# Expert phase: deeper software pipeline for row loading, normalisation, transpose and the high/low split, with the first tiles and the loop bounds rearranged

A Trainium2 kernel in raw Bass, reviewed for correctness before it was run.

## The reference

~~~python
import numpy as np
import jax
import jax.numpy as jnp
def _softmax(x, axis=-1):
    return jax.nn.softmax(x, axis=axis)
def _gelu(x):
    return jax.nn.gelu(x, approximate=True)
def _silu(x):
    return jax.nn.silu(x)
def _sigmoid(x):
    return jax.nn.sigmoid(x)
def _layernorm(x, axis=-1, eps=1e-05):
    m = jnp.mean(x, axis=axis, keepdims=True)
    v = jnp.var(x, axis=axis, keepdims=True)
    return (x - m) / jnp.sqrt(v + eps)
def _scatter_add(tgt, idx, src, axis=0):
    return tgt.at[idx].add(src)
def _segment_sum(src, seg, n):
    return jax.ops.segment_sum(src, seg, n)
kernel_name = 'mk_adj_ffn_d1_adj_r2_2a3826'
def setup_inputs(seed: int=0):
    np.random.seed(seed)
    _w = jnp.asarray
    def _rec_inputs():
        import jax
        import jax.numpy as jnp
        _gk = jax.random.key(seed)
        x = -0.0002928 + 1 * jax.random.normal(jax.random.fold_in(_gk, 1), (64, 128, 128), jnp.float32)
        _a = jax.random.bernoulli(jax.random.fold_in(_gk, 2), 0.03125, (64, 128, 128))
        _a = jnp.logical_or(_a, jnp.swapaxes(_a, -1, -2))
        _a = jnp.logical_or(_a, jnp.eye(128, dtype=bool))
        adj = _a.astype(jnp.int32)
        return (x, adj)
    x, adj = _rec_inputs()
    def _L0_gnn_setup():
        import jax, jax.numpy as jnp
        import numpy as np
        key = jax.random.key(seed)
        k1, k2, k3, k4 = jax.random.split(key, 4)
        B, N, F, U = (8, 1024, 128, 128)
        x = jax.random.normal(k1, (B, N, F), dtype=jnp.float32)
        adj = jax.random.randint(k2, (B, N, N), 0, 2, dtype=jnp.int32)
        W_msg = jax.random.normal(k3, (F, U), dtype=jnp.float32) / np.sqrt(F)
        W_upd = jax.random.normal(k4, (F, U), dtype=jnp.float32) / np.sqrt(F)
        bias = jnp.zeros((U,), dtype=jnp.float32)
        return {'x': x, 'adj': adj, 'W_msg': W_msg, 'W_upd': W_upd, 'bias': bias}
    _L0_gnn_all = _L0_gnn_setup()
    _L0_gnn_in = {k: v for k, v in _L0_gnn_all.items() if k in ('W_msg', 'W_upd', 'bias')}
    del _L0_gnn_all
    def _L0_ffn_setup():
        import jax, jax.numpy as jnp
        import numpy as np
        TOP_K = 2
        LN_EPS = 1e-05
        key = jax.random.key(seed)
        ks = jax.random.split(key, 8)
        B, S, D, E, H = (16, 512, 128, 8, 512)
        x = jax.random.normal(ks[0], (B, S, D), dtype=jnp.float32)
        Wr = jax.random.normal(ks[1], (D, E), dtype=jnp.float32) * 0.1
        br = jnp.zeros((E,), dtype=jnp.float32)
        ln_g = jnp.ones((E, D), dtype=jnp.float32)
        ln_b = jnp.zeros((E, D), dtype=jnp.float32)
        W1 = jax.random.normal(ks[2], (E, D, H), dtype=jnp.float32) * (1.0 / np.sqrt(D))
        b1 = jnp.zeros((E, H), dtype=jnp.float32)
        W2 = jax.random.normal(ks[3], (E, H, D), dtype=jnp.float32) * (1.0 / np.sqrt(H))
        b2 = jnp.zeros((E, D), dtype=jnp.float32)
        return {'x': x, 'Wr': Wr, 'br': br, 'ln_g': ln_g, 'ln_b': ln_b, 'W1': W1, 'b1': b1, 'W2': W2, 'b2': b2}
    _L0_ffn_all = _L0_ffn_setup()
    _L0_ffn_in = {k: v for k, v in _L0_ffn_all.items() if k in ('Wr', 'br', 'ln_g', 'ln_b', 'W1', 'b1', 'W2', 'b2')}
    del _L0_ffn_all
    return {'x': x, 'adj': adj, 'L0_gnn_W_msg': _L0_gnn_in['W_msg'], 'L0_gnn_W_upd': _L0_gnn_in['W_upd'], 'L0_gnn_bias': _L0_gnn_in['bias'], 'L0_ffn_Wr': _L0_ffn_in['Wr'], 'L0_ffn_br': _L0_ffn_in['br'], 'L0_ffn_ln_g': _L0_ffn_in['ln_g'], 'L0_ffn_ln_b': _L0_ffn_in['ln_b'], 'L0_ffn_W1': _L0_ffn_in['W1'], 'L0_ffn_b1': _L0_ffn_in['b1'], 'L0_ffn_W2': _L0_ffn_in['W2'], 'L0_ffn_b2': _L0_ffn_in['b2']}
def reference(x, adj, L0_gnn_W_msg, L0_gnn_W_upd, L0_gnn_bias, L0_ffn_Wr, L0_ffn_br, L0_ffn_ln_g, L0_ffn_ln_b, L0_ffn_W1, L0_ffn_b1, L0_ffn_W2, L0_ffn_b2):
    import jax
    import jax.numpy as jnp
    def _L0_gnn_ref(x, adj, W_msg, W_upd, bias):
        import jax, jax.numpy as jnp
        import numpy as np
        a = adj.astype(x.dtype)
        h = jnp.einsum('bnf,fu->bnu', x, W_msg)
        msg_sum = jnp.einsum('bij,biu->bju', a, h)
        deg = jnp.sum(a, axis=1)
        messages = jnp.where(deg[..., None] > 0, msg_sum / jnp.maximum(deg, 1.0)[..., None], 0.0)
        out = jnp.einsum('bnf,fu->bnu', x, W_upd) + messages + bias
        return jax.nn.relu(out)
    def _L0_ffn_ref(x, Wr, br, ln_g, ln_b, W1, b1, W2, b2):
        import jax, jax.numpy as jnp
        import numpy as np
        TOP_K = 2
        LN_EPS = 1e-05
        B, S, D = x.shape
        N = B * S
        xt = x.reshape(N, D)
        logits = xt @ Wr + br
        probs = jax.nn.softmax(logits, axis=-1)
        top_p, top_idx = jax.lax.top_k(probs, TOP_K)
        weights = top_p / top_p.sum(axis=-1, keepdims=True)
        mu = xt.mean(axis=-1, keepdims=True)
        var = ((xt - mu) ** 2).mean(axis=-1, keepdims=True)
        xn = (xt - mu) * jax.lax.rsqrt(var + LN_EPS)
        xe = xn[None, :, :] * ln_g[:, None, :] + ln_b[:, None, :]
        h = jax.nn.gelu(jnp.einsum('end,edh->enh', xe, W1) + b1[:, None, :], approximate=False)
        y = jnp.einsum('enh,ehd->end', h, W2) + b2[:, None, :]
        y_tok = jnp.transpose(y, (1, 0, 2))
        sel = jnp.take_along_axis(y_tok, top_idx[:, :, None], axis=1)
        out = (weights[:, :, None] * sel).sum(axis=1)
        return out.reshape(B, S, D)
    x = x + _L0_gnn_ref(_layernorm(x, axis=-1), adj, L0_gnn_W_msg, L0_gnn_W_upd, L0_gnn_bias)
    x = x + _L0_ffn_ref(_layernorm(x, axis=-1), L0_ffn_Wr, L0_ffn_br, L0_ffn_ln_g, L0_ffn_ln_b, L0_ffn_W1, L0_ffn_b1, L0_ffn_W2, L0_ffn_b2)
    return x
_drawn_inputs = setup_inputs
def setup_inputs(seed=0):
    import zlib
    import numpy as np
    out = dict(_drawn_inputs(seed))
    spreads = {'L0_gnn_bias': (0.0, 0.1),
     'L0_ffn_br': (0.0, 0.1),
     'L0_ffn_ln_g': (1.0, 0.2),
     'L0_ffn_ln_b': (0.0, 0.1),
     'L0_ffn_b1': (0.0, 0.1),
     'L0_ffn_b2': (0.0, 0.1)}
    factors = {}
    for name, (base, spread) in spreads.items():
        noise = np.random.default_rng([zlib.crc32(name.encode()), seed]).standard_normal(out[name].shape)
        drawn = base * np.exp(spread * noise) if base else spread * noise
        out[name] = jnp.asarray(drawn.astype(out[name].dtype))
    for name, factor in factors.items():
        out[name] = (out[name] * factor).astype(out[name].dtype)
    return out
~~~

## The kernel before

This version passed the check below.

Parts that the change does not touch are left out, as marked.

~~~python
import numpy as np
import concourse.bass as bass
from concourse import mybir
from contextlib import ExitStack
F32, F16, BF16, I32 = mybir.dt.float32, mybir.dt.float16, mybir.dt.bfloat16, mybir.dt.int32
ALU = mybir.AluOpType
ACT = mybir.ActivationFunctionType
AX = mybir.AxisListType
P = 128
B, N, D = 64, 128, 128
E, H = 8, 512
C = H // P
TOKENS = B * N
EPS = 1e-5
G = 8
HG = G // 2
STEPS = B // G
PAIRS = [(a, b) for a in range(E) for b in range(a + 1, E)]
NP = len(PAIRS)
SEG = TOKENS + P
PAD_SEG = NP * SEG
TILES = TOKENS // P + NP - 1
MU, RS, WA, WB, TOK, ROW = D, D + 1, D + 2, D + 3, D + 4, D + 8
BIG = -3.0e38
class Done:
# ... lines 26 to 31 left out
    def wait(self, mark):
        self.engine.wait_ge(self.sem, mark)
    def rebase(self, base):
        self.base, self.n = base, 0
def moe_gnn(nc, x, adj, W_msg, W_upd, bias, Wr, br, ln_g, ln_b, W1, b1, W2, b2, out):
    ctx = ExitStack()
    with ctx:
        def sb(name, shape, dt):
            return ctx.enter_context(nc.sbuf_tensor(name, shape, dt))
        def sem(name):
            return ctx.enter_context(nc.semaphore(name))
        rows = nc.dram_tensor("rows", (PAD_SEG + P, ROW), F32, kind="Internal").ap()
# ... lines 44 to 63 left out
        w2f = sb("w2f", [P, E, C, D], F32)
        w1h = [sb(f"w1h{c}", [P, E, P], F16) for c in range(C)]
        w1l = [sb(f"w1l{c}", [P, E, P], F16) for c in range(C)]
        w2h = [sb(f"w2h{c}", [P, E, D], F16) for c in range(C)]
        w2l = [sb(f"w2l{c}", [P, E, D], F16) for c in range(C)]
        b1c = [sb(f"b1c{c}", [P, E], F32) for c in range(C)]
        small_rows = sb("small_rows", [2 * E + E * C, P], F32)
        small_cols = sb("small_cols", [P, 2 * E + E * C], F32)
        b2row = sb("b2row", [2, E, D], F32)
        b2sc = sb("b2sc", [2, E, D], F32)
        b2hi = sb("b2hi", [2, E, D], F16)
        b2t = sb("b2t", [P, E, D], F16)
        b2hi32 = sb("b2hi32", [2, E, D], F32)
        halfsel = sb("halfsel", [2, 1], F32)
        ones2 = sb("ones2", [P, P], F16)
        b1s = sb("b1s", [P, C, E], F32)
        gsc = sb("gsc", [P, E], F32)
# ... lines 81 to 84 left out
        X = sb("X", [P, 2, G, D], F32)
        ADJ = sb("ADJ", [P, 2, G, N], I32)
        AF = sb("AF", [P, G, N], F32)
        XN = sb("XN", [P, G, D], F32)
        XNT = sb("XNT", [P, 2, HG * P], F32)
        AGT = sb("AGT", [P, 2, HG * P], F32)
        U = sb("U", [P, 2, HG, D], F32)
        T = sb("T", [P, 2, HG, D], F32)
        SR = sb("SR", [P, 2, G, ROW], F32)
        XT = sb("XT", [P, G, D], F32)
        XTT = sb("XTT", [P, 2, HG * P], F32)
# ... lines 96 to 104 left out
        L = sb("L", [P, 4, G, E], F32)
        rt = sb("rt", [P, 20, G], F32)
        oh = sb("oh", [P, G, NP], BF16)
        pre = sb("pre", [P, G + 1, NP], BF16)
        rk = sb("rk", [P, G, NP], F32)
        pos = sb("pos", [P, 2, G], I32)
        cntf = sb("cntf", [P, NP], F32)
        cnti = sb("cnti", [P, NP], I32)
        ntf = sb("ntf", [P, NP], F32)
        inc = sb("inc", [P, 2, NP], F32)
        tw = sb("tw", [P, 4, NP], F32)
        fld = sb("fld", [P, 4], F32)
        experts = sb("experts", [1, P, 4], I32)
        tile_row = sb("tile_row", [1, P], I32)
        fill = sb("fill", [1, NP], I32)
        RA = sb("RA", [P, 4, ROW], F32)
        RC = sb("RC", [P, 4, ROW], F32)
        xs = sb("xs", [P, 2, D], F32)
        xh = sb("xh", [P, 2, P], F16)
        xl = sb("xl", [P, 2, P], F16)
        gl = sb("gl", [P, 4, H], F32)
        hh = sb("hh", [P, 4, H], F16)
        hl = sb("hl", [P, 4, H], F16)
        o = sb("o", [P, 4, D], F32)
        o1 = sb("o1", [P, 2, D], F32)
        bank = [ctx.enter_context(nc.psum_tensor(f"bank{i}", [P, 512], F32)) for i in range(8)]
        consts = sem("consts")
        gnn_w = sem("gnn_w")
        ffn_w = sem("ffn_w")
        x_in = [sem(f"x_in{i}") for i in range(2)]
        adj_in = [sem(f"adj_in{i}") for i in range(2)]
        dve = sem("dve_done")
        setup_pe = sem("setup_pe")
        amax_in = sem("amax_in")
        amax_out = sem("amax_out")
# ... lines 140 to 152 left out
        weights_ready = sem("weights_ready")
        ra_in = [sem(f"ra_in{i}") for i in range(4)]
        rc_in = [sem(f"rc_in{i}") for i in range(4)]
        xs_ready, xtb_done, xh_ready, xl_ready = sem("xs_ready"), sem("xtb_done"), sem("xh_ready"), sem("xl_ready")
        z_done, g_ready, h_ready, y_done = sem("z_done"), sem("g_ready"), sem("h_ready"), sem("y_done")
        o_ready = sem("o_ready")
        passed = sem("passed")
        stored = [sem(f"stored{i}") for i in range(4)]
        block = ctx.enter_context(nc.Block())
        N_GNN_W = 5 + HG
        N_FFN_W = 6
        def wait_alone(eng, semaphore, value):
            eng.wait_ge(semaphore, value)
            eng.sem_inc(passed, 1)
        def live(j, lag, n):
            return not isinstance(j, int) or 0 <= j - lag < n
        def late(j, k):
            return not isinstance(j, int) or j - k >= 0
        def stage_a(step):
            for j in range(STEPS + 2):
                step(j, j // 2, j % 2)
        B_FIRST = 4
        B_TURNS = (TILES - 3 - B_FIRST) // 4
        B_LAST = B_FIRST + 4 * B_TURNS
        def stage_b(eng, step, last, rebase=None):
            for t in range(B_FIRST):
                step(t, t // 4, t % 4)
            with eng.Fori(1, 1 + B_TURNS) as i:
                if rebase:
                    rebase(i)
                for k in range(4):
                    step(4 * i + k, i, k)
            if rebase:
                rebase(1 + B_TURNS)
            for t in range(B_LAST, last):
                step(t, t // 4, t % 4)
        def load_experts(eng, t, n):
            return nc.values_load_multi_w_load_instructions(
                experts[0:1, bass.ds(t, 1), 0:n].rearrange("o t f -> o (t f)"), engines=[eng.engine], min_val=0,
                max_val=E - 1, skip_runtime_bounds_check_because="an expert's index times 0 or 1")[1]
        @block.sync
        def _(sp):
            def load(j, jh, par):
                if not live(j, 0, STEPS):
                    return
                if late(j, 2):
                    wait_alone(sp, x2_ready, 2 * (j - 1))
                    wait_alone(sp, adj_f32, j - 1)
                sp.dma_start(X[:, par], x[bass.ds(j * G, G)].rearrange("g n f -> n g f"))\
                    .then_inc(x_in[par], 16)
                sp.dma_start(ADJ[:, par], adj[bass.ds(j * G, G)].rearrange("g n f -> n g f"))\
                    .then_inc(adj_in[par], 16)
            for j in range(STEPS):
                load(j, j // 2, j % 2)
            sp.wait_ge(consts, N_CONSTS)
            sp.dma_start(rows[PAD_SEG:PAD_SEG + P, :], padrow[:, :]).then_inc(padded, 16)
            sp.wait_ge(fill_ready, 1)
            with sp.Fori(0, NP) as i:
                at = sp.value_load(fill[0:1, bass.ds(i, 1)], min_val=0, max_val=PAD_SEG - P)
                sp.dma_start(rows[bass.ds(at, P), :], padrow[:, :]).then_inc(padded, 16)
            for par in range(2):
                sp.wait_ge(scattered[par], 16 * G * STEPS // 2)
            sp.wait_ge(padded, 16 * (NP + 1))
            sp.wait_ge(tab_ready, 6)
            def tile_loads(t, th, q):
                if live(t, 0, TILES):
                    at = sp.value_load(tile_row[0:1, bass.ds(t, 1)], min_val=0, max_val=PAD_SEG)
                    if late(t, 4):
                        wait_alone(sp, xs_ready, t - 3)
                    sp.dma_start(RA[:, q], rows[bass.ds(at, P), :]).then_inc(ra_in[q], 16)
                    if late(t, 4):
                        wait_alone(sp, o_ready, t - 3)
                        wait_alone(sp, stored[q], 16 * th)
                    sp.dma_start(RC[:, q], rows[bass.ds(at, P), :]).then_inc(rc_in[q], 16)
            stage_b(sp, tile_loads, TILES)
            for q in range(4):
                sp.wait_ge(stored[q], 16 * len(range(q, TILES, 4)))
        @block.gpsimd
        def _(pool):
            n = [0]
            def const(instruction):
                instruction.then_inc(consts, 1)
                n[0] += 1
            def settle():
                pool.wait_ge(consts, n[0])
            const(pool.memset(ident[:], 0.0))
            const(pool.memset(ones_f[:], 1.0))
            const(pool.memset(ones_row[:], 1.0))
            const(pool.memset(tri[:], 1.0))
            const(pool.memset(ones_b[:], 1.0))
# ... lines 243 to 254 left out
            const(pool.iota(rev[:], pattern=[[0, G], [-1, E]], base=E, channel_multiplier=0,
                            allow_small_or_imprecise_dtypes=True))
            off = 0
            for a in range(E - 1):
                k = E - 1 - a
                const(pool.iota(keys[:, :, off:off + k], pattern=[[0, G], [-1, k]],
                                base=E * (E - a) + E - (a + 1), channel_multiplier=0,
                                allow_small_or_imprecise_dtypes=True))
                const(pool.iota(exp_a[:, off:off + k], pattern=[[0, k]], base=a, channel_multiplier=0,
                                allow_small_or_imprecise_dtypes=True))
                const(pool.iota(exp_b[:, off:off + k], pattern=[[1, k]], base=a + 1, channel_multiplier=0,
                                allow_small_or_imprecise_dtypes=True))
                off += k
            const(pool.iota(rowb[:], pattern=[[0, G], [SEG, NP]], base=0, channel_multiplier=0,
                            allow_small_or_imprecise_dtypes=True))
            const(pool.iota(tcol[:], pattern=[[0, 1]], base=0, channel_multiplier=1,
                            allow_small_or_imprecise_dtypes=True))
            const(pool.iota(halfsel[:], pattern=[[0, 1]], base=0, channel_multiplier=1,
                            allow_small_or_imprecise_dtypes=True))
            const(pool.iota(tok[:], pattern=[[P, G]], base=0, channel_multiplier=1,
                            allow_small_or_imprecise_dtypes=True))
            const(pool.iota(padrow[:, TOK:TOK + 1].bitcast(I32), pattern=[[0, 1]], base=TOKENS,
                            channel_multiplier=0))
# ... lines 278 to 281 left out
            def step(j, jh, par):
                if live(j, 0, STEPS):
                    pool.wait_ge(ve1_ready, j + 1)
                    if late(j, 1):
                        pool.wait_ge(xn_ready, G * j)
                    pool.tensor_tensor(r1[:], ve1[:], nhalf[:, 0:G], ALU.pow).then_inc(r1_ready, 1)
                if live(j, 1, STEPS):
                    pool.wait_ge(ve2_ready, j)
                    if late(j, 2):
                        pool.wait_ge(xt_ready, (G + 1) * (j - 1))
                    pool.tensor_tensor(r2[:].rearrange("p a g -> p (a g)"), ve2[:].rearrange("p a g -> p (a g)"),
                                       nhalf[:], ALU.pow).then_inc(r2_ready, 1)
                if live(j, 2, STEPS):
                    wait_alone(pool, pos_ready, j - 1)
                    for g in range(G):
                        pool.indirect_dma_start(rows[:, :], bass.IndirectOffsetOnAxis(ap=pos[:, par, g:g + 1], axis=0),
                                                SR[:, par, g, :], None).then_inc(scattered[par], 16)
                    pool.wait_ge(scattered[par], 16 * G * jh)
                    pool.sem_inc(rows_free, 1)
            stage_a(step)
            def store(t, th, q):
                if live(t, 0, TILES):
                    wait_alone(pool, o_ready, t + 1)
                    pool.indirect_dma_start(
                        out[:, :], bass.IndirectOffsetOnAxis(ap=RC[:, q, TOK:TOK + 1].bitcast(I32), axis=0),
                        o[:, q, :], None, bounds_check=TOKENS - 1, oob_is_err=False).then_inc(stored[q], 16)
            stage_b(pool, store, TILES)
        @block.scalar
        def _(act):
# ... lines 311 to 324 left out
            def step(j, jh, par):
# ... lines 326 to 328 left out
                if live(j, 0, STEPS):
                    act.wait_ge(adj_in[par], 16 * (jh + 1))
                    if late(j, 1):
                        act.wait_ge(ta_done, 2 * j)
                    nc.scalar.activation(AF[:], ADJ[:, par], ACT.Copy).then_inc(adj_f32, 1)
                    for h in range(2):
                        act.wait_ge(ta_done, 2 * j + h + 1)
                        if late(j, 1):
                            act.wait_ge(s2_done, 2 * (j - 1) + h + 1)
                        nc.scalar.activation(XNT[:, h], bank[0][:], ACT.Copy).then_inc(xnt_ready, 1)
                        nc.scalar.activation(AGT[:, h], bank[1][:], ACT.Copy).then_inc(xnt_ready, 1)
                    for h in range(2):
                        act.wait_ge(s2_done, 2 * j + h + 1)
                        if late(j, 1):
                            act.wait_ge(msg_used, HG * (2 * (j - 1) + h + 1))
                        nc.scalar.activation(U[:, h].rearrange("p g d -> p (g d)"), bank[2][:], ACT.Copy)\
                            .then_inc(u_ready, 1)
                if live(j, 1, STEPS):
                    for h in range(2):
                        act.wait_ge(xt_done, 2 * (j - 1) + h + 1)
                        if late(j, 2):
                            act.wait_ge(lg_done, 2 * (j - 2) + h + 1)
                        nc.scalar.activation(XTT[:, h], bank[0][:], ACT.Copy).then_inc(xtt_ready, 1)
            stage_a(step)
            def tile(t, th, q):
                def high(t, q):
                    act.wait_ge(xtb_done, t + 1)
                    nc.scalar.activation(xh[:, q % 2], bank[6 + q % 2][:, 0:P], ACT.Copy).then_inc(xh_ready, 1)
                def gelu(t, q, k, ex):
                    u = 2 * t + k
                    z = 2 * (q % 2) + k
                    wait_alone(act, z_done, u + 1)
                    for c in range(C):
                        nc.scalar.activation(gl[:, z, c * P:(c + 1) * P], bank[z][:, c * P:(c + 1) * P], ACT.Gelu,
                                             bias=b1c[c][:, bass.ds(ex, 1)], scale=sc[:, 2:3])\
                            .then_inc(g_ready, 1)
                if isinstance(t, int) and t == 0:
                    act.wait_ge(weights_ready, 1)
                    act.wait_ge(tab_ready, 6)
                    high(t, q)
                if live(t, 0, TILES):
                    ex = load_experts(act, t, 2)
                    for c in range(C):
                        for k in range(2):
                            act.lower_ap(b1c[c][:, bass.ds(ex[k], 1)])
                    gelu(t, q, 0, ex[0])
                if live(t, -1, TILES):
                    high(t + 1, (q + 1) % 4)
                if live(t, 0, TILES):
                    gelu(t, q, 1, ex[1])
            stage_b(act, tile, TILES)
        @block.tensor
        def _(pe):
            mm = nc.tensor.matmul
            pe.wait_ge(consts, N_CONSTS)
            pe.wait_ge(ffn_w, 16 * N_FFN_W)
            ns = 2 * E + E * C
            nc.tensor.transpose(bank[7][:, 0:ns], small_rows[:, :], ident[0:ns, 0:ns]).then_inc(setup_pe, 1)
            pe.wait_ge(dve, 1)
            for e in range(E):
                for c in range(C):
                    mm(bank[6][:, c * E + e:c * E + e + 1], w1f[:, e, c * P:(c + 1) * P], small_cols[:, E + e:E + e + 1],
                       start=True, stop=True).then_inc(setup_pe, 1)
            pe.wait_ge(gnn_w, 16 * N_GNN_W)
            def step(j, jh, par):
                if live(j, 2, STEPS):
                    pe.wait_ge(oh_ready, j - 1)
                    if late(j, 3):
                        pe.wait_ge(pos_ready, j - 2)
                    mm(bank[7][:, 0:G * NP], tri[:], oh[:].rearrange("p g n -> p (g n)"), start=True, stop=False)
                    mm(bank[7][:, 0:G * NP], ones_b[:], pre[:, 0:G].rearrange("p g n -> p (g n)"), start=False,
                       stop=True).then_inc(rank_done, 1)
                if live(j, 0, STEPS):
                    for h in range(2):
                        pe.wait_ge(xn_ready, G * j + HG * (h + 1))
                        if h == 0:
                            pe.wait_ge(adj_f32, j + 1)
                            if late(j, 1):
                                pe.wait_ge(deg_used, j)
                            if late(j, 2):
                                pe.wait_ge(xtt_ready, 2 * (j - 1))
                        if h == 1 or late(j, 1):
                            pe.wait_ge(xnt_ready, 2 * (2 * j + h))
                        for g in range(HG):
                            gg = h * HG + g
                            nc.tensor.transpose(bank[0][:, g * P:(g + 1) * P], XN[:, gg, :], ident[:])
                            mm(bank[1][:, g * P:(g + 1) * P], XN[:, gg, :], AF[:, gg, :], start=True, stop=True)
                            last = mm(bank[5][:, gg:gg + 1], AF[:, gg, :], ones_f[:], start=True, stop=True)
                        last.then_inc(ta_done, 1)
                    for h in range(2):
                        pe.wait_ge(xnt_ready, 2 * (2 * j + h + 1))
                        if h == 1 or late(j, 1):
                            pe.wait_ge(u_ready, 2 * j + h)
                        if late(j, 1):
                            pe.wait_ge(msg_used, HG * (2 * (j - 1) + h + 1))
                        mm(bank[2][:], ones_row[:], bias_row[:].rearrange("o g d -> o (g d)"), start=True, stop=False)
                        for g in range(HG):
                            mm(bank[2][:, g * P:(g + 1) * P], XNT[:, h, g * P:(g + 1) * P], wupd[:], start=False,
                               stop=(g == HG - 1))
                        for g in range(HG):
                            last = mm(bank[3 + h][:, g * P:(g + 1) * P], AGT[:, h, g * P:(g + 1) * P], wmsg[:],
                                      start=True, stop=True)
                        last.then_inc(s2_done, 1)
                if live(j, 1, STEPS):
                    for h in range(2):
                        pe.wait_ge(xt_ready, (G + 1) * (j - 1) + HG * (h + 1))
                        if h == 0:
                            if live(j, 0, STEPS):
                                pe.wait_ge(xnt_ready, 2 * (2 * j + 2))
                            elif late(j, 2):
                                pe.wait_ge(xtt_ready, 2 * (j - 1))
                        else:
                            pe.wait_ge(xtt_ready, 2 * (j - 1) + 1)
                        for g in range(HG):
                            last = nc.tensor.transpose(bank[0][:, g * P:(g + 1) * P], XT[:, h * HG + g, :], ident[:])
                        last.then_inc(xt_done, 1)
                    for h in range(2):
                        pe.wait_ge(xtt_ready, 2 * (j - 1) + h + 1)
                        if late(j, 2):
                            pe.wait_ge(lg_used, j - 1)
                        for g in range(HG):
                            gg = h * HG + g
                            last = mm(bank[6][:, gg * E:(gg + 1) * E], XTT[:, h, g * P:(g + 1) * P], wr[:],
                                      start=True, stop=True)
                        last.then_inc(lg_done, 1)
            stage_a(step)
            pe.wait_ge(pos_ready, STEPS)
            mm(bank[7][:, 0:NP], ones_b[:], pre[:, 0], start=True, stop=True).then_inc(total_done, 1)
            pe.wait_ge(fld_ready, 1)
            for f in range(3):
                mm(bank[5][0:1, f * P:(f + 1) * P], fld[:, f:f + 1], ident[:], start=True, stop=True)\
                    .then_inc(fld_row, 1)
            pe.wait_ge(weights_ready, 1)
            pe.wait_ge(tab_ready, 6)
            def turn(t, q):
                pe.wait_ge(xs_ready, t + 1)
                nc.tensor.transpose(bank[6 + q % 2][:, 0:P], xs[:, q % 2, :], ident[:]).then_inc(xtb_done, 1)
            def up(t, q, k, ex):
                z = 2 * (q % 2) + k
                if k == 0:
                    pe.wait_ge(xl_ready, t + 1)
                for c in range(C):
                    zz = bank[z][:, c * P:(c + 1) * P]
                    wh = w1h[c][:, bass.ds(ex, 1), :]
                    mm(zz, wh, xh[:, q % 2], start=True, stop=False)
                    mm(zz, wh, xl[:, q % 2], start=False, stop=False)
                    last = mm(zz, w1l[c][:, bass.ds(ex, 1), :], xh[:, q % 2], start=False, stop=True)
                last.then_inc(z_done, 1)
            def down(t, q, k, ex):
                u, z = 2 * t + k, 2 * (q % 2) + k
                pe.wait_ge(h_ready, 2 * (u + 1))
                y = bank[4 + q % 2][:, k * D:(k + 1) * D]
                mm(y, ones2[:], b2t[:, bass.ds(ex, 1), :], start=True, stop=False)
                for c in range(C):
                    mm(y, hh[:, z, c * P:(c + 1) * P], w2h[c][:, bass.ds(ex, 1), :], start=False, stop=False)
                    mm(y, hh[:, z, c * P:(c + 1) * P], w2l[c][:, bass.ds(ex, 1), :], start=False, stop=False)
                    last = mm(y, hl[:, z, c * P:(c + 1) * P], w2h[c][:, bass.ds(ex, 1), :], start=False,
                              stop=(c == C - 1))
                last.then_inc(y_done, 1)
            def addresses_up(ex):
                for c in range(C):
                    for w in (w1h, w1l):
                        pe.lower_ap(w[c][:, bass.ds(ex, 1), :], for_matmul_weights=True)
            def addresses_down(ex):
                pe.lower_ap(b2t[:, bass.ds(ex, 1), :])
                for c in range(C):
                    for w in (w2h, w2l):
                        pe.lower_ap(w[c][:, bass.ds(ex, 1), :])
            def tile(t, th, q):
                if isinstance(t, int) and t == 0:
                    turn(t, q)
                ex = load_experts(pe, t, 4)
                if live(t, 0, TILES):
                    addresses_up(ex[0])
                    up(t, q, 0, ex[0])
                if live(t, -1, TILES):
                    turn(t + 1, (q + 1) % 4)
                if live(t, 1, TILES):
                    addresses_down(ex[2])
                    down(t - 1, (q + 3) % 4, 0, ex[2])
                if live(t, 0, TILES):
                    addresses_up(ex[1])
                    up(t, q, 1, ex[1])
                if live(t, 1, TILES):
                    addresses_down(ex[3])
                    down(t - 1, (q + 3) % 4, 1, ex[3])
            stage_b(pe, tile, TILES + 1)
        @block.vector
        def _(v):
            ts, tt, stt = nc.vector.tensor_scalar, nc.vector.tensor_tensor, nc.vector.scalar_tensor_tensor
            done = Done(v, dve)
            v.wait_ge(consts, N_CONSTS)
# ... lines 521 to 523 left out
            v.wait_ge(gnn_w, 16 * N_GNN_W)
            m = done(nc.vector.tensor_reduce(amw[:], w1f[:], AX.X, ALU.max, apply_absolute_value=True))
            done(nc.vector.tensor_reduce(amax[:, 1:2], w2f[:].rearrange("p e c d -> p (e c d)"), AX.X, ALU.max,
                                         apply_absolute_value=True))
            done(nc.vector.tensor_reduce(amax[0:2, 3:4], b2row[:].rearrange("p e d -> p (e d)"), AX.X, ALU.max,
                                         apply_absolute_value=True))
            v.wait_ge(setup_pe, 1 + E * C)
            m = done(tt(b1s[:], bank[6][:, 0:E * C].rearrange("p (c e) -> p c e", c=C),
                        small_cols[:, 2 * E:].rearrange("p (e c) -> p c e", c=C), ALU.add))
            done.wait(m)
            for c in range(C):
                done(nc.vector.tensor_copy(b1c[c][:], b1s[:, c]))
            done(nc.vector.tensor_reduce(amax[:, 2:3], b1s[:].rearrange("p c e -> p (c e)"), AX.X, ALU.max, apply_absolute_value=True))
            m = done(tt(amw[:], amw[:], small_cols[:, 0:E], ALU.mult))
            done.wait(m)
            nc.vector.tensor_reduce(amax[:, 0:1], amw[:], AX.X, ALU.max, apply_absolute_value=True)\
                .then_inc(amax_in, 1)
            v.wait_ge(amax_out, 1)
# ... lines 542 to 574 left out
            for c in range(C):
                done(tt(w1l[c][:], w1f[:, :, c * P:(c + 1) * P], w1h[c][:], ALU.subtract))
                done(stt(w2l[c][:], w2f[:, :, c], sc[:, 4:5], w2h[c][:], ALU.mult, ALU.subtract))
            m = done(tt(b2hi32[:], b2sc[:], b2hi[:], ALU.subtract))
            done.wait(m)
            m = done(tt(b2hi32[:], b2hi32[:], b2hi[:], ALU.subtract))
            done.wait(m)
            stt(b2t[0:2].rearrange("p e d -> p (e d)"), b2hi32[:].rearrange("p e d -> p (e d)"), halfsel[:, 0:1],
                b2hi[:].rearrange("p e d -> p (e d)"), ALU.mult, ALU.add).then_inc(weights_ready, 1)
            l, q1, o1_, q2 = (L[:, i] for i in range(4))
            m1, k1, m2, k2, hi, key, gap, ex, den, w1_, w2_, sw, dw, sdw, lo = (rt[:, i] for i in range(15))
            shape = [P, G, E]
            def wide(a):
                return a.unsqueeze(2).to_broadcast(shape)
            def step(j, jh, par):
                if live(j, 2, STEPS):
# ... lines 591 to 607 left out
                    done.wait(m)
                    tt(gap, m2, m1, ALU.subtract).then_inc(gap_ready, 1)
                    m = done(tt(q1, q2, wide(m2), ALU.is_equal))
                    done.wait(m)
# ... lines 612 to 692 left out
                if live(j, 2, STEPS):
# ... lines 694 to 701 left out
                    done.wait(m)
                    m = done(tt(dw, w2_, w1_, ALU.subtract))
                    done.wait(m)
                    m = done(tt(sdw, sw, dw, ALU.mult))
                    done.wait(m)
                    done(tt(SR[:, par, :, WA], w1_, sdw, ALU.add))
                    done(tt(SR[:, par, :, WB], w2_, sdw, ALU.subtract))
                    done(nc.vector.tensor_copy(SR[:, par, :, TOK].bitcast(I32), tok[:]))
                    v.wait_ge(rank_done, j - 1)
# ... lines 711 to 715 left out
                    done.wait(m)
                    with nc.allow_low_precision(reason="sums of whole numbers below 2**24"):
                        nc.vector.tensor_reduce(pos[:, par], rk[:], AX.X, ALU.add).then_inc(pos_ready, 1)
            stage_a(step)
# ... lines 720 to 733 left out
            while s < NP:
# ... lines 735 to 737 left out
                a, s = 1 - a, 2 * s
            last = inc[:, a]
            m = done(tt(tw[:, 0], last, ntf[:], ALU.subtract))
            done.wait(m)
            done(ts(tw[:, 1], tw[:, 0], tcol[:, 0:1], None, ALU.is_le))
            m = done(ts(tw[:, 2], last, tcol[:, 0:1], None, ALU.is_gt))
            done.wait(m)
            m = done(tt(tw[:, 1], tw[:, 1], tw[:, 2], ALU.mult))
            m = done(ts(tw[:, 3], tw[:, 0], tcol[:, 0:1], -float(P), ALU.subtract, ALU.mult))
            done.wait(m)
            m = done(tt(tw[:, 3], tw[:, 3], rowb[:, 0], ALU.add))
            done.wait(m)
            m = done(ts(tw[:, 3], tw[:, 3], float(PAD_SEG), None, ALU.subtract))
            done.wait(m)
            m = done(tt(tw[:, 3], tw[:, 3], tw[:, 1], ALU.mult))
# ... lines 753 to 758 left out
            done.wait(m)
            ts(fld[:, 2:3], fld[:, 2:3], float(PAD_SEG), None, ALU.add).then_inc(fld_ready, 1)
            v.wait_ge(fld_row, 3)
            for k in range(2):
                nc.vector.tensor_copy(experts[:, :, k], bank[5][0:1, k * P:(k + 1) * P]).then_inc(tab_ready, 1)
                nc.vector.tensor_copy(experts[:, 1:, 2 + k], bank[5][0:1, k * P:(k + 1) * P - 1])\
                    .then_inc(tab_ready, 1)
            nc.vector.memset(experts[:, 0, 2:4], 0).then_inc(tab_ready, 1)
            nc.vector.tensor_copy(tile_row[:], bank[5][0:1, 2 * P:3 * P]).then_inc(tab_ready, 1)
            def normal(t, th, q):
                v.wait_ge(ra_in[q], 16 * (th + 1))
                ts(xs[:, q % 2], RA[:, q, 0:D], RA[:, q, MU:MU + 1], RA[:, q, RS:RS + 1], ALU.subtract, ALU.mult)\
                    .then_inc(xs_ready, 1)
            def low(t, q):
                v.wait_ge(xh_ready, t + 1)
                tt(xl[:, q % 2], bank[6 + q % 2][:, 0:P], xh[:, q % 2], ALU.subtract).then_inc(xl_ready, 1)
            def high_half(t, q, k):
                u, z = 2 * t + k, 2 * (q % 2) + k
                v.wait_ge(g_ready, C * (u + 1))
                ts(hh[:, z], gl[:, z], sc[:, 5:6], None, ALU.mult).then_inc(h_ready, 1)
            def low_half(t, q, k):
                u, z = 2 * t + k, 2 * (q % 2) + k
                v.wait_ge(h_ready, 2 * u + 1)
                stt(hl[:, z], gl[:, z], sc[:, 5:6], hh[:, z], ALU.mult, ALU.subtract).then_inc(h_ready, 1)
            def combine_a(t, th, q):
                v.wait_ge(y_done, 2 * (t + 1))
                v.wait_ge(rc_in[q], 16 * (th + 1))
                done(stt(o1[:, q % 2], bank[4 + q % 2][:, 0:D], RC[:, q, WA:WA + 1], RC[:, q, 0:D], ALU.mult,
                         ALU.add))
            def combine_b(t, th, q, a_done):
                done.wait(a_done)
                stt(o[:, q], bank[4 + q % 2][:, D:2 * D], RC[:, q, WB:WB + 1], o1[:, q % 2], ALU.mult, ALU.add)\
                    .then_inc(o_ready, 1)
            def tile(t, th, q):
                q2, th2 = (q + 2) % 4, th - (1 if q < 2 else 0)
                if isinstance(t, int) and t == 0:
                    normal(0, 0, 0)
                    normal(1, 0, 1)
                    low(0, 0)
                if live(t, 2, TILES):
                    combine_a(t - 2, th2, q2)
                    a_done = done.base + done.n
                if live(t, 0, TILES):
                    high_half(t, q, 0)
                if live(t, 2, TILES):
                    combine_b(t - 2, th2, q2, a_done)
                if live(t, 0, TILES):
                    low_half(t, q, 0)
                if live(t, -1, TILES):
                    low(t + 1, (q + 1) % 4)
                if live(t, 0, TILES):
                    high_half(t, q, 1)
                if live(t, -2, TILES):
                    normal(t + 2, th + (1 if q >= 2 else 0), q2)
                if live(t, 0, TILES):
                    low_half(t, q, 1)
            b0 = [done.base + done.n, 0]
            def rebase_b(i):
                done.rebase(b0[0] + (B_FIRST - 2) + (i - 1) * 4)
            stage_b(v, tile, TILES + 2, rebase_b)
N_CONSTS = 12 + 3 + 3 * (E - 1) + 5
RMAX = bass.bass_isa.ReduceOp.max
_INS = ["x", "adj", "L0_gnn_W_msg", "L0_gnn_W_upd", "L0_gnn_bias", "L0_ffn_Wr", "L0_ffn_br", "L0_ffn_ln_g",
        "L0_ffn_ln_b", "L0_ffn_W1", "L0_ffn_b1", "L0_ffn_W2", "L0_ffn_b2"]
def kernel(**inputs):
    import numpy as _np
    import concourse.bacc as _bacc
    from concourse.bass_utils import run_bass_kernel_spmd as _run
    nc = _bacc.Bacc("TRN2", target_bir_lowering=False, num_devices=1)
    arrays, args = {}, []
    for name in _INS:
        a = _np.ascontiguousarray(inputs[name])
        arrays[f"in_{name}"] = a
        args.append(nc.dram_tensor(f"in_{name}", a.shape, mybir.dt.from_np(a.dtype), kind="ExternalInput").ap())
    out = nc.dram_tensor("out_rows", (TOKENS, D), F32, kind="ExternalOutput").ap()
    moe_gnn(nc, *args, out)
    r = _run(nc, [arrays], core_ids=[0])
    return r.results[0]["out_rows"].reshape(B, N, D)
~~~

## The change

The change moves the preparation of each expert tile further ahead of its use. Rows for normalisation are loaded three tiles ahead, normalised three tiles ahead, and transposed and split into fp16 high and low parts two tiles ahead, so that the first matmuls of a tile find their input ready. `xh` and `xl` grow from two slots to four to hold the extra tiles in flight. Eight tiles are now unrolled before the loop, and a helper `near` derives tile, turn and slot for a shifted index.

~~~diff
--- before.py
+++ after.py
@@ -119,10 +119,10 @@
         fill = sb("fill", [1, NP], I32)
         RA = sb("RA", [P, 4, ROW], F32)
         RC = sb("RC", [P, 4, ROW], F32)
         xs = sb("xs", [P, 2, D], F32)
-        xh = sb("xh", [P, 2, P], F16)
-        xl = sb("xl", [P, 2, P], F16)
+        xh = sb("xh", [P, 4, P], F16)
+        xl = sb("xl", [P, 4, P], F16)
         gl = sb("gl", [P, 4, H], F32)
         hh = sb("hh", [P, 4, H], F16)
         hl = sb("hl", [P, 4, H], F16)
         o = sb("o", [P, 4, D], F32)
@@ -170,21 +170,23 @@
             return not isinstance(j, int) or j - k >= 0
         def stage_a(step):
             for j in range(STEPS + 2):
                 step(j, j // 2, j % 2)
-        B_FIRST = 4
+        B_FIRST = 8
         B_TURNS = (TILES - 3 - B_FIRST) // 4
         B_LAST = B_FIRST + 4 * B_TURNS
+        def near(t, th, q, k):
+            return t + k, th + (q + k) // 4, (q + k) % 4
         def stage_b(eng, step, last, rebase=None):
             for t in range(B_FIRST):
                 step(t, t // 4, t % 4)
-            with eng.Fori(1, 1 + B_TURNS) as i:
+            with eng.Fori(B_FIRST // 4, B_LAST // 4) as i:
                 if rebase:
                     rebase(i)
                 for k in range(4):
                     step(4 * i + k, i, k)
             if rebase:
-                rebase(1 + B_TURNS)
+                rebase(B_LAST // 4)
             for t in range(B_LAST, last):
                 step(t, t // 4, t % 4)
         def load_experts(eng, t, n):
             return nc.values_load_multi_w_load_instructions(
@@ -213,19 +215,26 @@
             for par in range(2):
                 sp.wait_ge(scattered[par], 16 * G * STEPS // 2)
             sp.wait_ge(padded, 16 * (NP + 1))
             sp.wait_ge(tab_ready, 6)
-            def tile_loads(t, th, q):
+            def load_rows(t, th, q):
                 if live(t, 0, TILES):
                     at = sp.value_load(tile_row[0:1, bass.ds(t, 1)], min_val=0, max_val=PAD_SEG)
-                    if late(t, 4):
-                        wait_alone(sp, xs_ready, t - 3)
-                    sp.dma_start(RA[:, q], rows[bass.ds(at, P), :]).then_inc(ra_in[q], 16)
                     if late(t, 4):
                         wait_alone(sp, o_ready, t - 3)
                         wait_alone(sp, stored[q], 16 * th)
                     sp.dma_start(RC[:, q], rows[bass.ds(at, P), :]).then_inc(rc_in[q], 16)
-            stage_b(sp, tile_loads, TILES)
+                t3, _, q3 = near(t, th, q, 3)
+                if live(t, -3, TILES):
+                    load_ra(t3, q3)
+            def load_ra(t, q):
+                at = sp.value_load(tile_row[0:1, bass.ds(t, 1)], min_val=0, max_val=PAD_SEG)
+                if late(t, 4):
+                    wait_alone(sp, xs_ready, t - 3)
+                sp.dma_start(RA[:, q], rows[bass.ds(at, P), :]).then_inc(ra_in[q], 16)
+            for t in range(3):
+                load_ra(t, t)
+            stage_b(sp, load_rows, TILES)
             for q in range(4):
                 sp.wait_ge(stored[q], 16 * len(range(q, TILES, 4)))
         @block.gpsimd
         def _(pool):
@@ -352,9 +361,9 @@
             stage_a(step)
             def tile(t, th, q):
                 def high(t, q):
                     act.wait_ge(xtb_done, t + 1)
-                    nc.scalar.activation(xh[:, q % 2], bank[6 + q % 2][:, 0:P], ACT.Copy).then_inc(xh_ready, 1)
+                    nc.scalar.activation(xh[:, q], bank[6 + q % 2][:, 0:P], ACT.Copy).then_inc(xh_ready, 1)
                 def gelu(t, q, k, ex):
                     u = 2 * t + k
                     z = 2 * (q % 2) + k
                     wait_alone(act, z_done, u + 1)
@@ -364,17 +373,18 @@
                             .then_inc(g_ready, 1)
                 if isinstance(t, int) and t == 0:
                     act.wait_ge(weights_ready, 1)
                     act.wait_ge(tab_ready, 6)
-                    high(t, q)
+                    high(0, 0)
+                    high(1, 1)
                 if live(t, 0, TILES):
                     ex = load_experts(act, t, 2)
                     for c in range(C):
                         for k in range(2):
                             act.lower_ap(b1c[c][:, bass.ds(ex[k], 1)])
                     gelu(t, q, 0, ex[0])
-                if live(t, -1, TILES):
-                    high(t + 1, (q + 1) % 4)
+                if live(t, -2, TILES):
+                    high(t + 2, (q + 2) % 4)
                 if live(t, 0, TILES):
                     gelu(t, q, 1, ex[1])
             stage_b(act, tile, TILES)
         @block.tensor
@@ -469,11 +479,11 @@
                     pe.wait_ge(xl_ready, t + 1)
                 for c in range(C):
                     zz = bank[z][:, c * P:(c + 1) * P]
                     wh = w1h[c][:, bass.ds(ex, 1), :]
-                    mm(zz, wh, xh[:, q % 2], start=True, stop=False)
-                    mm(zz, wh, xl[:, q % 2], start=False, stop=False)
-                    last = mm(zz, w1l[c][:, bass.ds(ex, 1), :], xh[:, q % 2], start=False, stop=True)
+                    mm(zz, wh, xh[:, q], start=True, stop=False)
+                    mm(zz, wh, xl[:, q], start=False, stop=False)
+                    last = mm(zz, w1l[c][:, bass.ds(ex, 1), :], xh[:, q], start=False, stop=True)
                 last.then_inc(z_done, 1)
             def down(t, q, k, ex):
                 u, z = 2 * t + k, 2 * (q % 2) + k
                 pe.wait_ge(h_ready, 2 * (u + 1))
@@ -495,15 +505,16 @@
                     for w in (w2h, w2l):
                         pe.lower_ap(w[c][:, bass.ds(ex, 1), :])
             def tile(t, th, q):
                 if isinstance(t, int) and t == 0:
-                    turn(t, q)
+                    turn(0, 0)
+                    turn(1, 1)
                 ex = load_experts(pe, t, 4)
                 if live(t, 0, TILES):
                     addresses_up(ex[0])
                     up(t, q, 0, ex[0])
-                if live(t, -1, TILES):
-                    turn(t + 1, (q + 1) % 4)
+                if live(t, -2, TILES):
+                    turn(t + 2, (q + 2) % 4)
                 if live(t, 1, TILES):
                     addresses_down(ex[2])
                     down(t - 1, (q + 3) % 4, 0, ex[2])
                 if live(t, 0, TILES):
@@ -770,9 +781,9 @@
                 ts(xs[:, q % 2], RA[:, q, 0:D], RA[:, q, MU:MU + 1], RA[:, q, RS:RS + 1], ALU.subtract, ALU.mult)\
                     .then_inc(xs_ready, 1)
             def low(t, q):
                 v.wait_ge(xh_ready, t + 1)
-                tt(xl[:, q % 2], bank[6 + q % 2][:, 0:P], xh[:, q % 2], ALU.subtract).then_inc(xl_ready, 1)
+                tt(xl[:, q], bank[6 + q % 2][:, 0:P], xh[:, q], ALU.subtract).then_inc(xl_ready, 1)
             def high_half(t, q, k):
                 u, z = 2 * t + k, 2 * (q % 2) + k
                 v.wait_ge(g_ready, C * (u + 1))
                 ts(hh[:, z], gl[:, z], sc[:, 5:6], None, ALU.mult).then_inc(h_ready, 1)
@@ -789,13 +800,15 @@
                 done.wait(a_done)
                 stt(o[:, q], bank[4 + q % 2][:, D:2 * D], RC[:, q, WB:WB + 1], o1[:, q % 2], ALU.mult, ALU.add)\
                     .then_inc(o_ready, 1)
             def tile(t, th, q):
-                q2, th2 = (q + 2) % 4, th - (1 if q < 2 else 0)
+                _, th2, q2 = near(t, th, q, -2)
                 if isinstance(t, int) and t == 0:
                     normal(0, 0, 0)
                     normal(1, 0, 1)
                     low(0, 0)
+                    low(1, 1)
+                    normal(2, 0, 2)
                 if live(t, 2, TILES):
                     combine_a(t - 2, th2, q2)
                     a_done = done.base + done.n
                 if live(t, 0, TILES):
@@ -803,19 +816,19 @@
                 if live(t, 2, TILES):
                     combine_b(t - 2, th2, q2, a_done)
                 if live(t, 0, TILES):
                     low_half(t, q, 0)
-                if live(t, -1, TILES):
-                    low(t + 1, (q + 1) % 4)
+                if live(t, -2, TILES):
+                    low(t + 2, q2)
                 if live(t, 0, TILES):
                     high_half(t, q, 1)
-                if live(t, -2, TILES):
-                    normal(t + 2, th + (1 if q >= 2 else 0), q2)
+                if live(t, -3, TILES):
+                    normal(*near(t, th, q, 3))
                 if live(t, 0, TILES):
                     low_half(t, q, 1)
             b0 = [done.base + done.n, 0]
             def rebase_b(i):
-                done.rebase(b0[0] + (B_FIRST - 2) + (i - 1) * 4)
+                done.rebase(b0[0] + 4 * i - 2)
             stage_b(v, tile, TILES + 2, rebase_b)
 N_CONSTS = 12 + 3 + 3 * (E - 1) + 5
 RMAX = bass.bass_isa.ReduceOp.max
 _INS = ["x", "adj", "L0_gnn_W_msg", "L0_gnn_W_upd", "L0_gnn_bias", "L0_ffn_Wr", "L0_ffn_br", "L0_ffn_ln_g",
~~~

## The check

The check is the build for the chip, then a run in the instruction-level simulator with its race detector on. The run must end, and the outputs must be finite and agree with the reference within bounds. The ways it can end:

A. it passes
B. a data race: two accesses to the same memory (SBUF, PSUM or DRAM) that nothing orders, a PSUM bank conflict among them
C. a semaphore race: a wait that different increments can meet, or an increment or clear that is not ordered with a wait and can change what the wait sees
D. deadlock or hang: instructions wait on each other for ever, whether the build finds the cycle, the simulator stops, or the run times out
E. NaN or inf turns up in an output or on the way
F. wrong values: finite, but they differ from the reference by more than the check allows
G. a read of memory that was never written or still holds another tile's data, or an access out of bounds
H. the build refuses the kernel: no space, an operand or instruction that the hardware rules do not allow, or a check of the builder such as low-precision accumulation
I. the chip stops the program with an error

## The review, before the run

**Numbers.** `TILES` is 64 + 28 - 1 = 91. `B_FIRST` = 8 gives `B_TURNS` = 80 // 4 = 20 and `B_LAST` = 88. The loop runs i = 2..21, so t = 8..87. The furthest lookahead is t + 3 = 90, the last tile, so treating every looped `live` as true is right. The tail guards stop the RA loads and `normal` after t = 87, and `turn`, `high` and `low` after t = 88.

**`near`.** For k = -2, q = 0, 1 gives th - 1 and q = 2, 3 gives th, as the old code did. For k = 3, q = 0 gives th and the rest th + 1. They match `rc_in[q] >= 16 * (th + 1)` in `combine_a` and `ra_in[q] >= 16 * (th + 1)` in `normal`.

**`done` base.** By the start of turn i, combines 0..4i-3 have run, which is 4i - 2 increments. At i = 2 that is 6, and after the loop 4·22 - 2 = 86. `b0[0] + 4 * i - 2` agrees.

**RA.** SP writes and `normal` reads. `load_ra(t+3)` waits for `xs_ready` >= t, so `normal(t-1)`, the slot's previous reader, is done. Tiles 0..3 use fresh slots. At most one load per `ra_in` semaphore is in flight.

**RC and `o`.** The explicit waits on `o_ready` >= t - 3 and `stored[q]` >= 16·th remain. RC no longer follows the `xs_ready` wait in its own step, and nothing needed that.

**`xs` (two slots).** `normal(t+3)` reuses the slot that `turn(t+1)` read. In the same Vector step `low(t+2)` comes first and waits for `xh_ready` >= t + 3. That implies `xtb_done` >= t + 3, so `turn(t+1)` is over. In the prologue `normal(2)` follows `low(0)`, which closes `turn(0)`.

**Banks 6 and 7.** `turn(t+2)` overwrites the bank of `turn(t)`. `up(t, 0)` stands before it and waits for `xl_ready` >= t + 1, so `low(t)` has read the bank, and `high(t)` before it. The earlier `turn(1)` into bank 7 follows the count read through `fld_ready`. ACT and DVE reads of one bank are ordered by `xh_ready`.

**`xh`, `xl` (four slots).** `high(t+2)` reuses the slot of tile t - 2. It follows `gelu(t, 0)`, which waits for `z_done` >= 2t + 1, and both halves of `up(t-2)` ended at 2t - 2. `low(t+2)` inherits this through `xh_ready`. All writers and readers now index by q. Two slots would collide with `up(t, 1)`; four do not.

**Orders the moved `low` might have carried.** `up(t, k)` rewrites the bank that `gelu(t-2, k)` read. PE step t - 1 already ran `down(t-2, 1)`, which waits for `h_ready` >= 4(t-2) + 4, and that needs all of that tile's `g_ready`. The same chain frees `gl`. `hh` and `hl` are protected by `y_done` in `combine_a`. Banks 4 and 5 are safe because `low_half(t-1, 0)` comes after `combine_b(t-3)`.

**Deadlock.** PE `turn(t+2)` needs `normal(t+2)`, in Vector step t - 1. ACT `high(t+2)` needs that turn. Vector `low(t+2)` needs that `high`. `normal(t+3)` needs SP step t, which waits for `xs_ready` >= t, made in Vector step t - 4, for the output of tile t - 4, made in Vector step t - 2, and for the store of that output. Every edge points backwards.

**Start.** SP loads RA 0..2 before its first step. Vector runs `normal` 0 and 1, `low` 0 and 1, then `normal(2)`. PE runs two turns and ACT two highs before tile 0's experts. The counts fit: `turn(2)` needs `xs_ready` 3, which the prologue supplies.

**Space.** `xh` and `xl` add 1 KiB per partition together. The buffers come to roughly 170 to 180 KiB, against the ≈208 KiB that the Trainium skill's SBUF page calls usable.

**Numerics.** The arithmetic and the accumulation flags of each matmul are unchanged.

**Least trusted.** The `xs` slot is the least trusted place: it still has two buffers under a three-tile lookahead and is safe only through the indirect chain in `low(t+2)`. After that come register expressions such as `th + -1`, where the old code wrote `th - 1`.

A 0.88, B 0.04, C 0.02, D 0.02, E 0.002, F 0.013, G 0.005, H 0.015, I 0.005

Forecast: A

## The result

The version passed the check.

## An earlier try

An earlier version of this change failed with a data race:

~~~text
RaceCondition: Single-core race (core 0)
WRITE(RC) without proper synchronization with prior op READ(RC) which is DVE instruction #985, but this WRITE is only synchronized with DVE instructions through #979. The current op is SDMA packets on HWDGE queue of SP (qSPDynamicHW) engines 0,1,2,3,4,5,6,7,8,9,10,11,12,13,14,15 (#64 on engine 0).
Prior Instruction I-6510 : DVE TensorScalarPtr wait:S[rc_in0]>=32 out=[dt.float32@o1_set:[[256, 128], [1, 128]]] in=[dt.float32@bank4_set:[[512, 128], [1, 128]], dt.float32@RC_set+130:[[544, 128], [1, 1]], dt.float32@RC_set:[[544, 128], [1, 128]]] op0=AluOpType.mult reverse0=False op1=AluOpType.add reverse1=False apply_transpose=False is_tensor_scalar_addr=False is_scalar_tensor_tensor=True is_tensor_tensor_scan=False negate_second_output=False  update:S[dve_done]++1
Current Instruction I-452 :  SP DMACopy out=[dt.float32@RC_set:[[544, 128], [1, 136]], R64[SP_bcreg0_lo:SP_bcreg0_hi]] in=[dt.float32@rows_set:R[SP_tmp_450][[136, 128], [1, 136]], R64[SP_bcreg0_lo:SP_bcreg0_hi]] queue=qSPDynamicHW mode=Copy oob_is_err=True cce_op=AluOpType.bypass single_packet=False ant_dge_precooked=True  update:S[rc_in0]+=16
~~~

From that version to this one:

~~~diff
--- before.py
+++ after.py
@@ -173,25 +173,25 @@
                 step(j, j // 2, j % 2)
         B_FIRST = 8
         B_TURNS = (TILES - 3 - B_FIRST) // 4
         B_LAST = B_FIRST + 4 * B_TURNS
         def near(t, th, q, k):
             return t + k, th + (q + k) // 4, (q + k) % 4
         def stage_b(eng, step, last, rebase=None):
             for t in range(B_FIRST):
                 step(t, t // 4, t % 4)
-            with eng.Fori(1, 1 + B_TURNS) as i:
+            with eng.Fori(B_FIRST // 4, B_LAST // 4) as i:
                 if rebase:
                     rebase(i)
                 for k in range(4):
                     step(4 * i + k, i, k)
             if rebase:
-                rebase(1 + B_TURNS)
+                rebase(B_LAST // 4)
             for t in range(B_LAST, last):
                 step(t, t // 4, t % 4)
         def load_experts(eng, t, n):
             return nc.values_load_multi_w_load_instructions(
                 experts[0:1, bass.ds(t, 1), 0:n].rearrange("o t f -> o (t f)"), engines=[eng.engine], min_val=0,
                 max_val=E - 1, skip_runtime_bounds_check_because="an expert's index times 0 or 1")[1]
         @block.sync
         def _(sp):
             def load(j, jh, par):
@@ -821,19 +821,19 @@
                     low(t + 2, q2)
                 if live(t, 0, TILES):
                     high_half(t, q, 1)
                 if live(t, -3, TILES):
                     normal(*near(t, th, q, 3))
                 if live(t, 0, TILES):
                     low_half(t, q, 1)
             b0 = [done.base + done.n, 0]
             def rebase_b(i):
-                done.rebase(b0[0] + (B_FIRST - 2) + (i - 1) * 4)
+                done.rebase(b0[0] + 4 * i - 2)
             stage_b(v, tile, TILES + 2, rebase_b)
 N_CONSTS = 12 + 3 + 3 * (E - 1) + 5
 RMAX = bass.bass_isa.ReduceOp.max
 _INS = ["x", "adj", "L0_gnn_W_msg", "L0_gnn_W_upd", "L0_gnn_bias", "L0_ffn_Wr", "L0_ffn_br", "L0_ffn_ln_g",
         "L0_ffn_ln_b", "L0_ffn_W1", "L0_ffn_b1", "L0_ffn_W2", "L0_ffn_b2"]
 def kernel(**inputs):
     import numpy as _np
     import concourse.bacc as _bacc
     from concourse.bass_utils import run_bass_kernel_spmd as _run
~~~

## Which parts matter

Each of these was run through the same check:

- the change without its part at lines 375 to 499 (from `if live(t, -1, TILES):`) of the kernel before: deadlocked ("DeadlockException: Deadlock detected! / simulate(): machine quiescent with 20 timeline(s) still parked — deadlock: /   core 0 I-1297: parked on SemWait { wait: SyncWait { sync_type: semaphore, id: 153, ant_name: Some("xtb_done"), wait_mode: sem_ge_imm, wait_value: Some(2), wait_reg: None }, receive_overhead_ns: 8 }")

## Why

The loop bounds are the riskiest part, and the earlier try decides them. That version unrolled eight tiles but still looped with `eng.Fori(1, 1 + B_TURNS)`, so i ran 1..20. Tiles 4..7 were run again in the first trip, and 84..87 never in the loop.

The race report fits this. The prior read waits for the immediate `S[rc_in0]>=32`, which is `16 * (th2 + 1)` with th2 = 1 in slot 0: `combine_a` of tile 4, in unrolled Vector step 6. The next slot-0 write on the SP engine after the unrolled steps is loop trip i = 1, k = 0, again t = 4. Its waits, `o_ready` >= 1 and `stored[0]` >= 16, had long been met. The strongest earlier SP wait was `o_ready` >= 4 in step 7, met by `combine_b` of tile 3. After it come `low_half`, `low`, `high_half`, `normal` and `low_half`, then `combine_a` of tile 4 as the sixth. That equals the distance from #979 to #985 if only data instructions are counted.

`eng.Fori(B_FIRST // 4, B_LAST // 4)` gives i = 2..21 and t = 8..87. The first looped write of RC slot 0 is now tile 8. It waits for `o_ready` >= 5, which `combine_b` of tile 4 supplies, and `stored[0]` >= 32.

The `done` base had to change together with the loop index. Six combines precede the loop. The old formula gives 6 at i = 1; `b0[0] + 4 * i - 2` gives 6 at i = 2. The old formula with the new bounds would give 10, so `combine_b` would wait for marks that its own engine had not yet issued (not run).

The start is the second risk, and the run with a part left out shows it. That run kept `high(1, 1)` on Scalar, `low(1, 1)` before `normal(2, 0, 2)` on Vector, and `turn(t + 2, ...)` inside the PE step. It restored the single `turn(t, q)` at t = 0 and, in the Scalar step, the old `high(t + 1, (q + 1) % 4)`, which was not reached.

- Scalar stands at `high(1, 1)`, which waits for `xtb_done` >= 2, the printed value.
- PE has issued `turn(0)` and `up(0, 0)` and stands at `turn(2)`, waiting for `xs_ready` >= 3.
- Vector stands at `low(1, 1)`, waiting for `xh_ready` >= 2, with `normal(2, 0, 2)` behind it in code order.

So Scalar waits for PE, PE for Vector, and Vector for Scalar. Only the `xtb_done` wait is printed; the other two are read from the code. With `turn(0, 0)` and `turn(1, 1)` both ahead of tile 0, the second increment needs only `xs_ready` >= 2, which `normal(1, 0, 1)` supplies.

`xs` keeps two slots under a three-tile lookahead. `normal(t+3)` reuses the slot that `turn(t+1)` read. `low(t + 2, q2)` stands before it and waits for `xh_ready` >= t + 3. That implies `xtb_done` >= t + 3, so the turn is over. An earlier wait in the same step carries the same order: `high_half(t, 0)` waits for `g_ready`, `gelu(t, 0)` for `z_done` >= 2t + 1, and `up(t, 0)` stands after `turn(t+1)` in the PE's code.

`xh` and `xl` need more than two slots because `high(t+2)` can run before `up(t, 1)` has read tile t. With four, the previous reader is `up(t-2)`, which `gelu(t, 0)` has passed by waiting for `z_done` >= 2t + 1. The reduced run also had the old `q % 2` index in `up`, but it stopped at the start, so it says nothing of the slot count. Two slots: not run.

Banks 6 and 7 are kept by `pe.wait_ge(xl_ready, t + 1)` in `up(t, 0)`, ahead of `turn(t+2)`.

The evidence does not settle the smallest safe slot counts, nor whether the deeper pipeline is faster.

## On a chip

No chip run is shown, so speed and on-chip accuracy are both open. The Trainium skill's ScalarE page describes activations as table-driven cubics with a per-function error budget, and nothing shown says whether the simulator reproduces the Gelu table's errors. The new orders rest on explicit semaphore waits and on each engine's program order, but only the simulator is shown to have exercised them.

## The review in hindsight

The forecast of A was right. The deciding step was the first paragraph, "The loop runs i = 2..21, so t = 8..87", together with the check of the `done` base at i = 2 and after the loop. The earlier try went wrong on exactly those bounds, and the same count applied to it would have shown tiles 4..7 issued twice.

One real gap lies in the start. The review says "`turn(2)` needs `xs_ready` 3, which the prologue supplies", and it lists `normal(2)` after `low` 0 and 1, but it does not note that `low(1, 1)` depends on the second turn through `high(1, 1)`. The run with a part left out deadlocks on that chain. "Every edge points backwards" was worked out for the steady steps, and the first steps, listed in code order, deserved the same tracing of waits. They are sound here because both turns precede tile 0.

The place named as least trusted, the `xs` slot, was not touched by any run, and "safe only through the indirect chain in `low(t+2)`" was too narrow, since in each step `high_half(t, 0)` already waits for work that follows `turn(t+1)` on the PE. The two failures shown came from the loop bounds and the start.

## What to carry to other kernels

When the number of unrolled leading steps changes, recompute the loop's first and last index, every tile number derived from it, and any semaphore base that counts earlier increments. A repeated tile finds its waits already met, so the fault can appear as a race on a buffer whose waits look correct. When a pipeline gets deeper, write out the prologue of each engine in code order and trace each of the first waits to the instruction that meets it: a second `high` on Scalar and a second `low` on Vector at the start, with a single turn on the PE, deadlocked here.
